# A change to a kernel

A Trainium2 kernel in raw Bass. Each change is traced through the code before it is run; then its result is given, and at the end why.

## The inputs

From the reference program:

~~~python
kernel_name = 'mk_vit_tower_d2_tok_img512_r4_47bc6d'
~~~

The reference program's inputs, by name, type and shape:

~~~text
x: float32 [128, 3, 176, 208]
L0_tok_W: float32 [128, 768]
L0_tok_b: float32 [128]
L0_tok_cls_token: float32 [1, 1, 128]
L0_tok_pos_emb: float32 [1, 144, 1]
L0_attn_ln_w: float32 [128]
L0_attn_ln_b: float32 [128]
L0_attn_in_proj_w: float32 [768, 128]
L0_attn_in_proj_b: float32 [768]
L0_attn_conv_w: float32 [256, 1, 4]
L0_attn_conv_b: float32 [256]
L0_attn_delta_w: float32 [256, 128]
L0_attn_delta_b: float32 [256]
L0_attn_state_mix: float32 [256]
L0_attn_skip_scale: float32 [256]
L0_attn_out_proj_w: float32 [128, 256]
L0_attn_out_proj_b: float32 [128]
L0_ffn_mr_w: float32 [3, 128, 128]
L0_ffn_mr_b: float32 [3, 128]
L0_ffn_mv_w: float32 [3, 128, 128]
L0_ffn_mv_b: float32 [3, 128]
L0_ffn_mv_alpha: float32 [3]
L0_ffn_gate_w: float32 [128, 8]
L0_ffn_gate_b: float32 [8]
L0_ffn_e_w1: float32 [8, 128, 512]
L0_ffn_e_b1: float32 [8, 512]
L0_ffn_e_w2: float32 [8, 512, 128]
L0_ffn_e_b2: float32 [8, 128]
L0_ffn_ln1_g: float32 [128]
L0_ffn_ln1_b: float32 [128]
L0_ffn_ln2_g: float32 [128]
L0_ffn_ln2_b: float32 [128]
L0_ffn_ln3_g: float32 [128]
L0_ffn_ln3_b: float32 [128]
L1_attn_w_qkv: float32 [128, 384]
L1_attn_b_qkv: float32 [384]
L1_attn_w_out: float32 [128, 128]
L1_attn_b_out: float32 [128]
L1_ffn_Wg: float32 [128, 16]
L1_ffn_bg: float32 [16]
L1_ffn_We: float32 [16, 128, 128]
L1_ffn_be: float32 [16, 128]
~~~

## The kernel

This version passes the check below. Parts that the changes do not touch are left out, as marked.

~~~python
from contextlib import ExitStack
import numpy as np
import concourse.bass as bass
from concourse import mybir
F32 = mybir.dt.float32
I32 = mybir.dt.int32
ALU = mybir.AluOpType
ACT = mybir.ActivationFunctionType
AX_X = mybir.AxisListType.X
D = 128
PATCH = 16
CHANNELS = 3
KC = CHANNELS * PATCH * PATCH // 128
GW, GH = 176 // PATCH, 208 // PATCH
NPATCH = GW * GH
S = NPATCH + 1
IMGS = 4
T = IMGS * S
T2 = T // 2
G = 96
NG = T // G
E = 8
FF = 512
FC = FF // 128
BLK = 512
CB = BLK // 128
HEADS = 8
HD = D // HEADS
WIN = 32
QB = 16
NQB = S // QB
KW = 96
KPAD = 224
NWIN = (NQB + 1) // 2
UB = 4
NU = IMGS * NQB // UB
E2 = 16
EPS = 1e-5
NEG = -1e30
COLS = {}
# ... lines 41 to 45 left out
NCOLS = sum(n for _, n in COLS.values())
ROWS = {}
for _name, _n in (("pos", S), ("alpha", 3), ("gate_b", E), ("bg", E2)):
    ROWS[_name] = (sum(n for _, n in ROWS.values()), _n)
NROWS = sum(n for _, n in ROWS.values())
def sizes(images):
    tokens = images * S
    region = -(-tokens // BLK) * BLK + BLK
    blocks = (2 * tokens + E * (BLK - 1)) // BLK
    blocks += blocks % 2
    return tokens, region, blocks
# ... lines 57 to 97 left out
def build(nc, images, a):
    tokens, REGION, NB = sizes(images)
    ITERS = images // (2 * IMGS)
    cw, _ = const_tiles()
    rw, _ = const_rows(images)
    KMAX = rw["kblk"][1]
    assert S % QB == 0 and S % 4 == 0 and T % G == 0 and IMGS * NQB % UB == 0
    with ExitStack() as ctx:
        def sem(name):
            return ctx.enter_context(nc.semaphore(name))
        def sems(name):
            return [sem(f"{name}{s}") for s in range(2)]
        def sb(name, shape, dt=F32, where=ctx):
            return where.enter_context(nc.sbuf_tensor(name, shape, dt))
        expert_in = nc.dram_tensor("expert_in", (E * REGION + BLK, D), F32, kind="Internal").ap()
        expert_out = nc.dram_tensor("expert_out", (NB * BLK, D), F32, kind="Internal").ap()
        h1_dram = nc.dram_tensor("h1_dram", (128, tokens), F32, kind="Internal").ap()
        x2_dram = nc.dram_tensor("x2_dram", (128, tokens), F32, kind="Internal").ap()
        P = [[ctx.enter_context(nc.psum_tensor(f"psum{s}{k}", [128, 2, 512], F32)) for k in range(2)]
             for s in range(2)]
        def pv(s, k):
            return P[s][k][:, :, 0:T2]
        def two(ap):
            return ap.rearrange("p (g n) -> p g n", g=2)
        def four(ap):
            return ap.rearrange("p (m n) -> p m n", m=IMGS)
        def two_two(ap):
            return ap.rearrange("p (g m) n -> p g m n", g=2)
        def pv4(s, k):
            return pv(s, k).rearrange("p g (m n) -> p g m n", m=2)
        cst = sb("cst", [128, sum(n for _, n in cw.values())])
        crow = sb("crow", [128, sum(n for _, n in rw.values())])
        col = sb("col", [128, NCOLS])
        row = sb("row", [128, NROWS])
        def C(name):
            o, n = cw[name]
            return cst[:, o:o + n]
        def R(name):
            o, n = rw[name]
            return crow[:, o:o + n]
        def V(name, k=0):
            o, n = COLS[name]
            return col[:, o + k:o + k + 1]
        def RR(name):
            o, n = ROWS[name]
            return row[:, o:o + n]
        slots = sb("slots", [G, ITERS * 4 * NG])
        weights = sb("weights", [G, ITERS * 4 * NG])
        out_rows = sb("out_rows", [G, ITERS * 4 * NG])
        chosen = sb("chosen", [G, E])
        table = sb("table", [1, 2 * NB], I32)
        tails = sb("tails", [1, E], I32)
        loaded = sem("loaded")
        prep = sem("prep")
        prep_act = sem("prep_act")
        prep_pe = sem("prep_pe")
        consts_ready = sem("consts_ready")
        centered, squared, variance = sems("centered"), sems("squared"), sems("variance")
        logvar, rstd, normed = sems("logvar"), sems("rstd"), sems("normed")
        def ln_pe(pe, s, src, k):
            for g in range(2):
                last = nc.tensor.matmul(P[s][1][:, g, 0:T2], C("center"), two(src)[:, g, :], start=True, stop=True)
            last.then_inc(centered[s], 1)
        def ln_pe_var(pe, s, sq, k):
            pe.wait_ge(squared[s], k + 1)
            for g in range(2):
                last = nc.tensor.matmul(P[s][0][:, g, 0:T2], C("mean"), two(sq)[:, g, :], start=True, stop=True)
            last.then_inc(variance[s], 1)
        def ln_act_square(act, s, sq, k):
            act.wait_ge(centered[s], k + 1)
            nc.scalar.activation(two(sq), pv(s, 1), ACT.Square).then_inc(squared[s], 1)
        def ln_act_rstd(act, s, r, k, kr):
            act.wait_ge(variance[s], k + 1)
            nc.scalar.activation(two(r), pv(s, 0), ACT.Ln, bias=eps_col[:, 0:1]).then_inc(logvar[s], 1)
            act.wait_ge(logvar[s], kr + 1)
            nc.scalar.activation(r, r, ACT.Exp, scale=-0.5).then_inc(rstd[s], 1)
        eps_col = sb("eps_col", [128, 2])
        mem_a = ExitStack()
        w_tok = sb("w_tok", [128, KC, D], F32, mem_a)
        w_in = sb("w_in", [128, 8, 128], F32, mem_a)
        w_out = sb("w_out", [128, 2, D], F32, mem_a)
        w_mr = sb("w_mr", [128, 3, D], F32, mem_a)
        w_mv = sb("w_mv", [128, 3, D], F32, mem_a)
        w_gate = sb("w_gate", [128, E], F32, mem_a)
        in_bias = sb("in_bias", [128, 8], F32, mem_a)
        in_half = sb("in_half", [128, 8], F32, mem_a)
        taps = sb("taps", [128, 8], F32, mem_a)
        conv_b = sb("conv_b", [128, 2], F32, mem_a)
        decay = sb("decay", [128, 2], F32, mem_a)
# ... lines 187 to 190 left out
        def pair(name, shape, dt=F32, where=None):
            return [sb(f"{name}{s}", shape, dt, where or mem_a) for s in range(2)]
# ... lines 193 to 209 left out
        DELTA, DRIVE, PROJ, GATE = (0, 1), (2, 3), (4, 5), (6, 7)
        x_landed, tok_done, embedded = sems("x_landed"), sems("tok_done"), sems("embedded")
        res_done = sems("res_done")
        unit_done, unit_act = sems("unit_done"), sems("unit_act")
        delta_step = sems("delta_step")
        mix_step = sems("mix_step")
        out_done, h1_ready, h1_stored = sems("out_done"), sems("h1_ready"), sems("h1_stored")
        ffn_step, mr_done = sems("ffn_step"), sems("mr_done")
        mv_done, gelu_done = sems("mv_done"), sems("gelu_done")
        x2_stored, logits_done = sems("x2_stored"), sems("logits_done")
        turned, rows_ready, route_step = sems("turned"), sems("rows_ready"), sems("route_step")
        wexp_done, rank_done, slots_ready, scattered = (sems("wexp_done"), sems("rank_done"), sems("slots_ready"),
                                                        sems("scattered"))
        chosen_new = sem("chosen_new")
        LNA = 4
        RSA = LNA + 1
        MIX = 11
        FFN = 11
        x0, x1, view = xn1, xn2, [[unit[s][u] for u in (0, 1, 2)] for s in range(2)]
        pre = rb
        def a_range(i, s):
            return bass.DynSlice((2 * i + s) * T, T)
        def a_sync(sp):
            for dst, src in ((cst, "cst"), (crow, "crow"), (col, "col"), (row, "row"), (w_tok, "w_tok"),
                             (w_in, "w_in"), (w_out, "w_out"), (w_mr, "w_mr"), (w_mv, "w_mv"), (w_gate, "w_gate")):
                src = a[src]
                if src.shape[0] == 1:
                    src = src.to_broadcast([128, src.shape[1]])
                sp.dma_start(dst[:], src).then_inc(loaded, 16)
            with sp.Fori(0, ITERS) as i:
                for s in range(2):
                    sp.wait_ge(tok_done[s], i)
                    sp.dma_start(xin[s][:], a["x"][bass.DynSlice(2 * i + s, 1)].rearrange("o p k n -> (o p) k n")
                                 ).then_inc(x_landed[s], 16)
                for s in range(2):
                    sp.wait_ge(h1_ready[s], i + 1)
                    sp.dma_start(h1_dram[:, a_range(i, s)], h1[s][:]).then_inc(h1_stored[s], 16)
                for s in range(2):
                    sp.wait_ge(ffn_step[s], FFN * i + 11)
                    sp.dma_start(x2_dram[:, a_range(i, s)], x2[s][:]).then_inc(x2_stored[s], 16)
            for s in range(2):
                sp.wait_ge(h1_stored[s], 16 * ITERS)
                sp.wait_ge(x2_stored[s], 16 * ITERS)
        NLOADS = 10
        def a_prep_vector(v):
            n = [0]
            def step(ins):
                n[0] += 1
                ins.then_inc(prep, 1)
            def settle():
                v.wait_ge(prep, n[0])
            step(v.memset(eps_col[:, 0:1], EPS))
            step(v.memset(eps_col[:, 1:2], EPS * EPS))
            step(v.memset(chosen[:], 0.0))
            for s in range(2):
                for c in range(2):
                    step(v.memset(pj[s][c][:], 0.0))
            v.wait_ge(loaded, 16 * NLOADS)
            v.wait_ge(prep_pe, 1)
            step(v.tensor_scalar(w_in[:], w_in[:], V("ln_w"), None, ALU.mult))
            o, _ = COLS["in_b"]
            step(v.tensor_tensor(in_bias[:], P[0][0][:, 0, 0:8], col[:, o:o + 8], ALU.add))
            settle()
            step(v.tensor_scalar(in_half[:], in_bias[:], 0.5, None, ALU.mult))
            for c in range(2):
                o, _ = COLS["conv_w"]
                step(v.tensor_scalar(taps[:, 4 * c:4 * c + 4], col[:, o + 4 * c:o + 4 * c + 4], V("skip", c), None,
                                     ALU.mult))
# ... lines 278 to 307 left out
        def a_prep_scalar(act):
            act.wait_ge(loaded, 16 * NLOADS)
            o, _ = COLS["state_mix"]
            nc.scalar.activation(decay[:], col[:, o:o + 2], ACT.Tanh, scale=0.5).then_inc(prep_act, 1)
            act.wait_ge(consts_ready, 1)
            nc.scalar.activation(alpha[:], alpha[:], ACT.Exp).then_inc(prep_act, 1)
        def a_prep_tensor(pe):
            pe.wait_ge(loaded, 16 * NLOADS)
            for u in range(8):
                last = nc.tensor.matmul(P[0][0][:, 0, u:u + 1], w_in[:, u, :], V("ln_b"), start=True, stop=True)
            last.then_inc(prep_pe, 1)
        def a_tensor(pe):
            a_prep_tensor(pe)
            pe.wait_ge(consts_ready, 2)
            with pe.Fori(0, ITERS) as i:
                for s in range(2):
                    pe.wait_ge(x_landed[s], 16 * i + 16)
                    pe.wait_ge(slots_ready[s], i)
                    for g in range(2):
                        for k in range(KC):
                            last = nc.tensor.matmul(P[s][0][:, g, 0:2 * NPATCH], w_tok[:, k, :],
                                                    xin[s][:, k, g * 2 * NPATCH:(g + 1) * 2 * NPATCH],
                                                    start=(k == 0), stop=(k == KC - 1))
                    last.then_inc(tok_done[s], 1)
                for s in range(2):
                    pe.wait_ge(embedded[s], 2 * i + 2)
# ... lines 334 to 337 left out
                for u in range(8):
                    for s in range(2):
                        if u == 0:
                            pe.wait_ge(normed[s], 2 * i + 2)
                        if u >= 2:
                            pe.wait_ge(unit_act[s], 8 * i + u - 1)
                        for g in range(2):
                            last = nc.tensor.matmul(P[s][u % 2][:, g, 0:T2], w_in[:, u, :], two(xn2[s][:])[:, g, :],
                                                    start=True, stop=True)
                        last.then_inc(unit_done[s], 1)
                for s in range(2):
                    pe.wait_ge(mix_step[s], 2 * MIX * (i + 1))
                    pe.wait_ge(unit_act[s], 8 * i + 8)
                    for g in range(2):
                        for c in range(2):
# ... lines 353 to 355 left out
                for s in range(2):
                    pe.wait_ge(h1_ready[s], i + 1)
                    ln_pe(pe, s, h1[s][:], LNA * i + 1)
                for s in range(2):
                    ln_pe_var(pe, s, sq[s][:], LNA * i + 1)
                for s in range(2):
                    pe.wait_ge(ffn_step[s], FFN * i + 3)
                    for g in range(2):
                        dst = P[s][0][:, g, 0:T2]
# ... lines 365 to 370 left out
                for s in range(2):
                    pe.wait_ge(ffn_step[s], FFN * i + 4)
                    ln_pe(pe, s, pre[s][:], LNA * i + 2)
                for s in range(2):
                    ln_pe_var(pe, s, sq[s][:], LNA * i + 2)
                for k in range(3):
                    for s in range(2):
                        if k == 0:
                            pe.wait_ge(ffn_step[s], FFN * i + 6)
                        if k == 2:
                            pe.wait_ge(gelu_done[s], 3 * i + 1)
# ... lines 382 to 385 left out
                for s in range(2):
                    pe.wait_ge(ffn_step[s], FFN * i + 9)
                    ln_pe(pe, s, pre[s][:], LNA * i + 3)
                for s in range(2):
                    ln_pe_var(pe, s, sq[s][:], LNA * i + 3)
                for s in range(2):
                    pe.wait_ge(ffn_step[s], FFN * i + 11)
                    for g in range(NG):
                        last = nc.tensor.matmul(P[s][0][0:G, 0, g * E:(g + 1) * E], x2[s][:, g * G:(g + 1) * G],
# ... lines 395 to 404 left out
                    nc.tensor.matmul(dst, C("before")[0:G, :], picks[s][:], start=True, stop=False)
# ... lines 406 to 411 left out
        ROUTE = 25
        def a_scalar(act):
# ... lines 414 to 416 left out
            with act.Fori(0, ITERS) as i:
# ... lines 418 to 428 left out
                for u in range(8):
                    for s in range(2):
# ... lines 431 to 435 left out
                        if u in PROJ:
                            ins = nc.scalar.activation(two(zproj[s][u - PROJ[0]][:]), pv(s, u % 2), ACT.Identity,
                                                       bias=in_bias[:, u:u + 1])
                        ins.then_inc(unit_act[s], 1)
                act.preload_act_table_set("natural_log_exp_and_others")
                for n in (1, 2):
# ... lines 442 to 464 left out
        def a_vector(v):
            a_prep_vector(v)
            with v.Fori(0, ITERS) as i:
                for s in range(2):
                    v.wait_ge(tok_done[s], i + 1)
                    for g in range(2):
                        v.tensor_tensor(four(h0[s][:])[:, 2 * g:2 * g + 2, 1:S],
# ... lines 472 to 479 left out
                for c in range(2):
                    for s in range(2):
                        v.wait_ge(unit_act[s], 8 * i + PROJ[c] + 1)
                        v.scalar_tensor_tensor(out=pj[s][c][:, :, 3:], in0=four(unit[s][PROJ[c]][:]), scalar=1.0,
                                               in1=four(zproj[s][c][:]), op0=ALU.add, op1=ALU.mult
# ... lines 485 to 496 left out
                    for s in range(2):
                        v.wait_ge(delta_step[s], 4 * i + 2 * c + 2)
                        for m in range(IMGS):
                            v.tensor_tensor_scan(four(unit[s][DRIVE[c]][:])[:, m, :],
                                                 decay[:, c:c + 1].to_broadcast([128, S]),
                                                 four(unit[s][DELTA[c]][:])[:, m, :], 0.0, ALU.mult, ALU.add
                                                 ).then_inc(mix_step[s], 1)
                    for s in range(2):
# ... lines 505 to 507 left out
                    for s in range(2):
                        v.wait_ge(mix_step[s], MIX * (2 * i + c) + 6 + IMGS)
                        v.wait_ge(unit_act[s], 8 * i + GATE[c] + 1)
                        v.scalar_tensor_tensor(out=acc[s][c][:], in0=unit[s][GATE[c]][:], scalar=1.0,
                                               in1=acc[s][c][:], op0=ALU.add, op1=ALU.mult).then_inc(mix_step[s], 1)
                for s in range(2):
# ... lines 514 to 516 left out
                    v.scalar_tensor_tensor(out=two(h1[s][:]), in0=pv(s, 0), scalar=V("out_b"), in1=two(res[s][:]),
                                           op0=ALU.add, op1=ALU.add).then_inc(h1_ready[s], 1)
                for s in range(2):
                    v.wait_ge(rstd[s], RSA * i + 3)
                    v.tensor_tensor(two(x0[s][:]), pv(s, 1), two(ra[s][:]), ALU.mult).then_inc(ffn_step[s], 1)
                for s in range(2):
                    v.wait_ge(ffn_step[s], FFN * i + 1)
                    p2 = x0[s][:].rearrange("p (n k) -> p n k", k=2)
                    v.tensor_tensor(pool2[s][:], p2[:, :, 0], p2[:, :, 1], ALU.add).then_inc(ffn_step[s], 1)
                for s in range(2):
                    v.wait_ge(ffn_step[s], FFN * i + 2)
                    p4 = pool2[s][:].rearrange("p (n k) -> p n k", k=2)
                    v.tensor_tensor(pool4[s][:], p4[:, :, 0], p4[:, :, 1], ALU.add).then_inc(ffn_step[s], 1)
                for s in range(2):
                    v.wait_ge(mr_done[s], i + 1)
                    v.scalar_tensor_tensor(out=two(pre[s][:]), in0=pv(s, 0), scalar=mr_bias[:, 0:1],
                                           in1=two(x0[s][:]), op0=ALU.add, op1=ALU.add).then_inc(ffn_step[s], 1)
                for s in range(2):
                    v.wait_ge(rstd[s], RSA * i + 4)
                    v.scalar_tensor_tensor(out=two(x1[s][:]), in0=pv(s, 1), scalar=V("ln1_g"), in1=two(ra[s][:]),
                                           op0=ALU.mult, op1=ALU.mult).then_inc(ffn_step[s], 1)
                for s in range(2):
                    v.wait_ge(ffn_step[s], FFN * i + 5)
                    v.tensor_scalar(x1[s][:], x1[s][:], V("ln1_b"), None, ALU.add).then_inc(ffn_step[s], 1)
                for k in range(3):
                    for s in range(2):
                        v.wait_ge(gelu_done[s], 3 * i + k + 1)
                        if k:
                            v.wait_ge(ffn_step[s], FFN * i + 6 + k)
                        v.scalar_tensor_tensor(out=pre[s][:], in0=view[s][k][:], scalar=alpha[:, k:k + 1],
                                               in1=(pre if k else x1)[s][:], op0=ALU.mult, op1=ALU.add
                                               ).then_inc(ffn_step[s], 1)
                for s in range(2):
                    v.wait_ge(rstd[s], RSA * i + 5)
                    v.wait_ge(x2_stored[s], 16 * i)
                    v.scalar_tensor_tensor(out=two(x2[s][:]), in0=pv(s, 1), scalar=V("ln2_g"), in1=two(ra[s][:]),
                                           op0=ALU.mult, op1=ALU.mult).then_inc(ffn_step[s], 1)
                for s in range(2):
                    v.wait_ge(ffn_step[s], FFN * i + 10)
                    v.tensor_scalar(x2[s][:], x2[s][:], V("ln2_b"), None, ALU.add).then_inc(ffn_step[s], 1)
                a_route(v, i)
        def a_route(v, i):
            def over_e(ap):
                return ap.unsqueeze(2).to_broadcast([G, NG, E])
            rev = R("rev")[0:G, :].unsqueeze(1).to_broadcast([G, NG, E])
            done = [[0, 0]]
            def both(make):
                n = done[0][0]
                for s in range(2):
                    if n:
                        v.wait_ge(route_step[s], ROUTE * i + n)
                    make(s).then_inc(route_step[s], 1)
                done[0][0] += 1
# ... lines 570 to 590 left out
            def at(tile, s, choice):
                return tile[:, bass.DynSlice(i * 4 * NG + s * 2 * NG + choice * NG, NG)]
            both(lambda s: v.reciprocal(wsum[s][:], wsum[s][:]))
            both(lambda s: v.tensor_copy(at(weights, s, 0), wsum[s][:]))
            both(lambda s: v.tensor_tensor(at(weights, s, 1), wexp[s][:], wsum[s][:], ALU.mult))
            for s in range(2):
                v.wait_ge(rank_done[s], i + 1)
                v.wait_ge(chosen_new, 2 * i + s)
                v.wait_ge(route_step[s], ROUTE * i + 19)
                v.tensor_tensor(chosen[:], chosen[:], newly[s][:], ALU.add).then_inc(chosen_new, 1)
                v.tensor_tensor(cand[s][:], P[s][0][0:G, 1, 0:NG * E].rearrange("p (g e) -> p g e", e=E),
                                R("first")[0:G, :].unsqueeze(1).to_broadcast([G, NG, E]), ALU.add
                                ).then_inc(route_step[s], 1)
            done[0][0] = 20
            for choice, pick in ((0, pick1), (1, pick2)):
                both(lambda s: v.tensor_tensor(logit[s][:], cand[s][:], pick[s][:], ALU.mult))
                both(lambda s: v.tensor_reduce(slot[s][:, choice * NG:(choice + 1) * NG], logit[s][:], AX_X,
                                               ALU.add))
            both(lambda s: v.tensor_copy(slots[:, bass.DynSlice(i * 4 * NG + s * 2 * NG, 2 * NG)], slot[s][:]))
            assert done[0][0] == ROUTE
            for s in range(2):
                v.wait_ge(scattered[s], 16 * 2 * NG * i)
                v.tensor_copy(slot_i[s][:], slot[s][:]).then_inc(slots_ready[s], 1)
        def a_pool(pool):
            with pool.Fori(0, ITERS) as i:
                for s in range(2):
                    pool.wait_ge(embedded[s], 2 * i + 2)
                    pool.wait_ge(normed[s], 2 * i + 1)
                    pool.tensor_tensor(res[s][:], h0[s][:], xn1[s][:], ALU.add).then_inc(res_done[s], 1)
                for c in range(2):
                    for s in range(2):
                        pool.wait_ge(unit_act[s], 8 * i + DELTA[c] + 1)
                        pool.tensor_scalar(unit[s][DELTA[c]][:], unit[s][DELTA[c]][:], 1.0, 2e-4, ALU.add, ALU.max
                                           ).then_inc(delta_step[s], 1)
                    for s in range(2):
                        pool.wait_ge(unit_act[s], 8 * i + DRIVE[c] + 1)
                        pool.wait_ge(delta_step[s], 4 * i + 2 * c + 1)
                        pool.tensor_tensor(unit[s][DELTA[c]][:], unit[s][DELTA[c]][:], unit[s][DRIVE[c]][:], ALU.mult
                                           ).then_inc(delta_step[s], 1)
                for s in range(2):
                    pool.wait_ge(rows_ready[s], 2 * i + 2)
                    pool.wait_ge(slots_ready[s], i + 1)
                    for choice in range(2):
                        for g in range(NG):
                            n = choice * NG + g
                            pool.indirect_dma_start(
                                out=expert_in[:, :],
                                out_offset=bass.IndirectOffsetOnAxis(ap=slot_i[s][:, n:n + 1], axis=0),
                                in_=rows[s][:, g, :], in_offset=None).then_inc(scattered[s], 16)
            for s in range(2):
                pool.wait_ge(scattered[s], 16 * 2 * NG * ITERS)
        mem_a.close()
        mem_b = ExitStack()
        WCOLS = FF + FC * D + FC + 1
        w_blk = pair("w_blk", [128, WCOLS], F32, mem_b)
        rows_in, rows_out = pair("rows_in", [128, CB, D], F32, mem_b), pair("rows_out", [128, CB, D], F32, mem_b)
        x_t, y_t = pair("x_t", [128, BLK], F32, mem_b), pair("y_t", [128, BLK], F32, mem_b)
        hid = pair("hid", [128, FC, BLK], F32, mem_b)
        zeros = sb("zeros", [128, CB * D], F32, mem_b)
        count = sb("count", [128, E], F32, mem_b)
        nblk, ends, ones_e = (sb("nblk", [128, E], F32, mem_b), sb("ends", [128, E], F32, mem_b),
                              sb("ones_e", [128, E], F32, mem_b))
        over = sb("over", [128, E, KMAX], F32, mem_b)
        past = sb("past", [1, NB, E], F32, mem_b)
        blk_e, blk_done = sb("blk_e", [1, NB], F32, mem_b), sb("blk_done", [1, NB], F32, mem_b)
        shift = sb("shift", [128, E], F32, mem_b)
        moved = sb("moved", [G, ITERS * 4 * NG], F32, mem_b)
        count_done, table_step, table_ready = sem("count_done"), sem("table_step"), sem("table_ready")
        out_rows_step, zero_filled = sem("out_rows_step"), sem("zero_filled")
        w_landed, r_landed, block_stored = sems("w_landed"), sems("r_landed"), sems("block_stored")
        in_turned, xt_ready, hid_done, hid_ready = (sems("in_turned"), sems("xt_ready"), sems("hid_done"),
                                                    sems("hid_ready"))
        y_done, yt_ready, out_turned, rows_out_ready = (sems("y_done"), sems("yt_ready"), sems("out_turned"),
                                                        sems("rows_out_ready"))
        TB = [P[s][0][:, 0, :] for s in range(2)]
        HB = [[P[s][0][:, 1, :], P[s][1][:, 0, :]] for s in range(2)]
        YB = [P[s][1][:, 1, :] for s in range(2)]
        def b_sync(sp):
            sp.wait_ge(table_ready, 1)
            for s in range(2):
                sp.wait_ge(scattered[s], 16 * 2 * NG * ITERS)
            for e in range(E + 1):
                if e < E:
                    n = sp.value_load(tails[0:1, e:e + 1], min_val=0, max_val=tokens)
                    at = bass.DynSlice(n + e * REGION, BLK)
                else:
                    at = slice(E * REGION, E * REGION + BLK)
                sp.dma_start(expert_in[at, :].rearrange("(p c) d -> p (c d)", c=CB), zeros[:]
                             ).then_inc(zero_filled, 16)
            sp.wait_ge(zero_filled, 16 * (E + 1))
            def load(n, s, k, first):
                if not first:
                    sp.wait_ge(yt_ready[s], k)
                e = sp.value_load(table[0:1, bass.DynSlice(NB + n, 1)], min_val=0, max_val=E - 1)
                sp.dma_start(w_blk[s][:], a["w_exp"][bass.DynSlice(e * 128, 128), :]).then_inc(w_landed[s], 16)
                r = sp.value_load(table[0:1, bass.DynSlice(n, 1)], min_val=0, max_val=E * REGION)
                sp.dma_start(rows_in[s][:].rearrange("p c d -> p (c d)"),
                             expert_in[bass.DynSlice(r, BLK), :].rearrange("(p c) d -> p (c d)", c=CB)
                             ).then_inc(r_landed[s], 16)
            def store(n, s, k):
                sp.wait_ge(rows_out_ready[s], k + 1)
                sp.dma_start(expert_out[bass.DynSlice(n * BLK, BLK), :].rearrange("(p c) d -> p (c d)", c=CB),
                             rows_out[s][:].rearrange("p c d -> p (c d)")).then_inc(block_stored[s], 16)
            for s in range(2):
                load(s, s, 0, True)
            with sp.Fori(1, NB // 2) as i:
                for s in range(2):
                    load(2 * i + s, s, i, False)
                    store(2 * i + s - 2, s, i - 1)
            for s in range(2):
                store(NB - 2 + s, s, NB // 2 - 1)
            for s in range(2):
                sp.wait_ge(block_stored[s], 16 * (NB // 2))
        def b_tensor(pe):
            pe.wait_ge(chosen_new, 2 * ITERS)
            for s in range(2):
                pe.wait_ge(rows_ready[s], 2 * ITERS)
                pe.wait_ge(slots_ready[s], ITERS)
            nc.tensor.matmul(YB[0][:, 0:E], C("ones")[0:G, :], chosen[:], start=True, stop=True).then_inc(count_done, 1)
            def turn_in(s, k):
                pe.wait_ge(r_landed[s], 16 * k + 16)
                for c in range(CB):
                    last = nc.tensor.transpose(TB[s][:, c * 128:(c + 1) * 128], rows_in[s][:, c, :], C("ident"))
                last.then_inc(in_turned[s], 1)
            def hidden(s, k, c):
                if c == 0:
                    pe.wait_ge(w_landed[s], 16 * k + 16)
                    pe.wait_ge(xt_ready[s], k + 1)
                if c >= 2:
                    pe.wait_ge(hid_ready[s], FC * k + c - 1)
                nc.tensor.matmul(HB[s][c % 2], w_blk[s][:, c * 128:(c + 1) * 128], x_t[s][:], start=True, stop=True
                                 ).then_inc(hid_done[s], 1)
            def outputs(s, k):
                for c in range(FC):
                    pe.wait_ge(hid_ready[s], FC * k + c + 1)
                    last = nc.tensor.matmul(YB[s], w_blk[s][:, FF + c * D:FF + (c + 1) * D], hid[s][:, c, :],
                                            start=(c == 0), stop=(c == FC - 1))
                last.then_inc(y_done[s], 1)
            def turn_out(s, k):
                pe.wait_ge(yt_ready[s], k + 1)
                for c in range(CB):
                    last = nc.tensor.transpose(TB[s][:, c * 128:(c + 1) * 128], y_t[s][:, c * 128:(c + 1) * 128],
                                               C("ident"))
                last.then_inc(out_turned[s], 1)
            def block(s, k, first=False, final=False):
                hidden(s, k, 0)
                hidden(s, k, 1)
                if not first:
                    turn_out(1 - s, k - 1 + s)
                hidden(s, k, 2)
                hidden(s, k, 3)
                if not final:
                    if not first:
                        pe.wait_ge(rows_out_ready[1 - s], k + s)
                    turn_in(1 - s, k + s)
                outputs(s, k)
# ... lines 747 to 756 left out
        def b_scalar(act):
            act.preload_act_table(ACT.Gelu_apprx_tanh)
            with act.Fori(0, NB // 2) as i:
                for s in range(2):
                    for c in range(FC):
                        act.wait_ge(hid_done[s], FC * i + c + 1)
                        if c == 0:
                            act.wait_ge(y_done[s], i)
                        nc.scalar.activation(hid[s][:, c, :], HB[s][c % 2], ACT.Gelu_apprx_tanh,
                                             bias=w_blk[s][:, FF + FC * D + c:FF + FC * D + c + 1]
                                             ).then_inc(hid_ready[s], 1)
        def b_vector(v):
            n = [0]
            def chain(ins):
                n[0] += 1
                ins.then_inc(table_step, 1)
                v.wait_ge(table_step, n[0])
# ... lines 774 to 803 left out
            def take_in(s, k):
                v.wait_ge(in_turned[s], k + 1)
                v.tensor_copy(x_t[s][:], TB[s]).then_inc(xt_ready[s], 1)
            def block(s, k, first=False, final=False):
                if not first:
                    v.wait_ge(out_turned[1 - s], k + s)
                    v.wait_ge(block_stored[1 - s], 16 * (k - 1 + s))
                    v.tensor_copy(rows_out[1 - s][:].rearrange("p c d -> p (c d)"), TB[1 - s]
                                  ).then_inc(rows_out_ready[1 - s], 1)
                if not final:
                    take_in(1 - s, k + s)
                v.wait_ge(y_done[s], k + 1)
                v.tensor_scalar(y_t[s][:], YB[s], w_blk[s][:, WCOLS - 1:WCOLS], None, ALU.add
                                ).then_inc(yt_ready[s], 1)
            take_in(0, 0)
            block(0, 0, first=True)
# ... lines 820 to 826 left out
            v.wait_ge(block_stored[1], 16 * (NB // 2 - 1))
            v.tensor_copy(rows_out[1][:].rearrange("p c d -> p (c d)"), TB[1]).then_inc(rows_out_ready[1], 1)
        mem_b.close()
        mem_c = ExitStack()
        def pair_c(name, shape, dt=F32):
            return pair(name, shape, dt, mem_c)
# ... lines 833 to 851 left out
        l16, c16, p16 = (pair_c("l16", [1, IMGS, E2]), pair_c("c16", [1, IMGS, E2]), pair_c("p16", [1, IMGS, E2]))
        m16, b16, g16 = pair_c("m16", [1, IMGS]), pair_c("b16", [1, IMGS]), pair_c("g16", [1, IMGS])
        pick_i = pair_c("pick_i", [1, IMGS], I32)
        gate_bc = pair_c("gate_bc", [128, IMGS])
        wsel = pair_c("wsel", [128, IMGS, D + 1])
        outs = pair_c("outs", [128, T])
        loaded_c, c_ready = sem("loaded_c"), sem("c_ready")
        h_landed, choice_step, gathered = sems("h_landed"), sems("choice_step"), sems("gathered")
        moe_done, trunk_step = sems("moe_done"), sems("trunk_step")
        qk_done, qk_ready = sems("qk_done"), sems("qk_ready")
        val_done, val_ready, qdiag_ready = sems("val_done"), sems("val_ready"), sems("qdiag_ready")
        scores_done, soft_step, ex_ready = sems("scores_done"), sems("soft_step"), sems("ex_ready")
        ext_done, ext_ready, pv_done, own_ready = sems("ext_done"), sems("ext_ready"), sems("pv_done"), sems("own_ready")
        heads_done, att_ready, proj_done = sems("heads_done"), sems("att_ready"), sems("proj_done")
        tail_step, router_pe, pick_step, pick_exp = (sems("tail_step"), sems("router_pe"), sems("pick_step"),
                                                     sems("pick_exp"))
        gate_ready, wsel_landed = sems("gate_ready"), sems("wsel_landed")
        last_done, out_step, out_stored = sems("last_done"), sems("out_step"), sems("out_stored")
        LNC = 3
        LN0 = LNA * ITERS
        RS0 = RSA * ITERS
        TRUNK = 4
        TAIL = 4
        SOFT = 6
        def c_sync(sp):
            for dst, src in ((w_qkv, "w_qkv"), (w_att, "w_att"), (w_g, "w_g")):
                sp.dma_start(dst[:], a[src]).then_inc(loaded_c, 16)
            with sp.Fori(0, ITERS) as i:
                for s in range(2):
                    sp.wait_ge(trunk_step[s], TRUNK * i)
                    sp.dma_start(h1c[s][:], h1_dram[:, a_range(i, s)]).then_inc(h_landed[s], 16)
                    sp.dma_start(x2c[s][:], x2_dram[:, a_range(i, s)]).then_inc(h_landed[s], 16)
                for s in range(2):
                    sp.wait_ge(pick_step[s], PICK * (i + 1))
                    sp.wait_ge(out_step[s], (IMGS + 1) * i)
                    for m in range(IMGS):
                        e = sp.value_load(pick_i[s][0:1, m:m + 1], min_val=0, max_val=E2 - 1)
                        sp.dma_start(wsel[s][:, m, :], a["w_last"][bass.DynSlice(e * 128, 128), :]
                                     ).then_inc(wsel_landed[s], 16)
                for s in range(2):
                    sp.wait_ge(out_step[s], (IMGS + 1) * (i + 1))
                    sp.dma_start(a["out"][:, a_range(i, s)], outs[s][:]).then_inc(out_stored[s], 16)
            for s in range(2):
                sp.wait_ge(out_stored[s], 16 * ITERS)
        def c_pool(pool):
            for s in range(2):
                pool.wait_ge(block_stored[s], 16 * (NB // 2))
            with pool.Fori(0, ITERS) as i:
                for s in range(2):
                    pool.wait_ge(choice_step[s], 2 * i + 1)
                    pool.wait_ge(moe_done[s], i)
                    for n in range(2 * NG):
                        pool.indirect_dma_start(
                            out=ycho[s][:, n, :], out_offset=None, in_=expert_out[:, :],
                            in_offset=bass.IndirectOffsetOnAxis(ap=place[s][:, n:n + 1], axis=0)
                        ).then_inc(gathered[s], 16)
                for u in range(NU):
                    for s in range(2):
                        if u == 0:
                            pool.wait_ge(qk_ready[s], 2 * i + 1)
                        if u >= 2:
                            pool.wait_ge(scores_done[s], NU * i + u - 1)
                        pool.tensor_tensor(
                            qdiag[s][u % 2][:],
                            qs[s][:, u * UB * QB:(u + 1) * UB * QB].rearrange("p (b q) -> p b q", b=UB).unsqueeze(2)
                            .to_broadcast([128, UB, HEADS, QB]),
                            C("head_rows").unsqueeze(1).unsqueeze(3).to_broadcast([128, UB, HEADS, QB]),
                            ALU.mult).then_inc(qdiag_ready[s], 1)
        def c_tensor(pe):
            pe.wait_ge(c_ready, 1)
            for s in range(2):
                pe.wait_ge(rows_out_ready[s], NB // 2)
            with pe.Fori(0, ITERS) as i:
                for s in range(2):
                    pe.wait_ge(gathered[s], 16 * 2 * NG * (i + 1))
                    pe.wait_ge(choice_step[s], 2 * i + 2)
                    pe.wait_ge(gate_ready[s], i)
                    for g in range(NG):
                        dst = P[s][0][:, g // 3, (g % 3) * G:(g % 3 + 1) * G]
                        for choice in range(2):
                            n = choice * NG + g
                            last = nc.tensor.matmul(dst, ycho[s][:, n, :], wdiag[s][:, n, :],
                                                    start=(choice == 0), stop=(choice == 1))
                    last.then_inc(moe_done[s], 1)
                for s in range(2):
                    pe.wait_ge(trunk_step[s], TRUNK * i + 1)
                    pe.wait_ge(out_step[s], (IMGS + 1) * i)
                    ln_pe(pe, s, prec[s][:], LN0 + LNC * i)
                for s in range(2):
                    ln_pe_var(pe, s, sqc[s][:], LN0 + LNC * i)
                for s in range(2):
                    pe.wait_ge(trunk_step[s], TRUNK * i + 3)
                    ln_pe(pe, s, h2[s][:], LN0 + LNC * i + 1)
                for s in range(2):
                    ln_pe_var(pe, s, sqc[s][:], LN0 + LNC * i + 1)
                for k in range(2):
                    for s in range(2):
                        if k == 0:
                            pe.wait_ge(trunk_step[s], TRUNK * i + 4)
                        for g in range(2):
                            last = nc.tensor.matmul(
# ... lines 953 to 1032 left out
                for s in range(2):
                    pe.wait_ge(pick_step[s], PICK * (i + 1))
                    nc.tensor.matmul(P[s][0][:, 0, 128:128 + IMGS], C("ones")[0:1, :], g16[s][:],
                                     start=True, stop=True).then_inc(router_pe[s], 1)
# ... lines 1037 to 1042 left out
        PICK = 12
        def c_scalar(act):
            act.preload_act_table_set("natural_log_exp_and_others")
            act.wait_ge(c_ready, 1)
            with act.Fori(0, ITERS) as i:
# ... lines 1048 to 1081 left out
                for s in range(2):
                    act.wait_ge(pick_step[s], PICK * i + 9)
                    nc.scalar.activation(p16[s][:], l16[s][:], ACT.Exp).then_inc(pick_exp[s], 1)
        def c_vector(v):
# ... lines 1086 to 1092 left out
            with v.Fori(0, ITERS) as i:
# ... lines 1094 to 1097 left out
                for s in range(2):
                    w = weights[:, bass.DynSlice(i * 4 * NG + s * 2 * NG, 2 * NG)]
                    v.wait_ge(moe_done[s], i)
                    v.tensor_tensor(wdiag[s][:], C("ident")[0:G, 0:G].unsqueeze(1).to_broadcast([G, 2 * NG, G]),
                                    w.unsqueeze(2).to_broadcast([G, 2 * NG, G]), ALU.mult).then_inc(choice_step[s], 1)
                for s in range(2):
                    v.wait_ge(moe_done[s], i + 1)
                    v.wait_ge(h_landed[s], 32 * i + 32)
                    v.tensor_tensor(two(prec[s][:]), pv(s, 0), two(x2c[s][:]), ALU.add).then_inc(trunk_step[s], 1)
                for s in range(2):
                    v.wait_ge(rstd[s], RS0 + LNC * i + 1)
                    v.scalar_tensor_tensor(out=two(xm[s][:]), in0=pv(s, 1), scalar=V("ln3_g"), in1=two(rc[s][:]),
                                           op0=ALU.mult, op1=ALU.mult).then_inc(trunk_step[s], 1)
                for s in range(2):
                    v.wait_ge(trunk_step[s], TRUNK * i + 2)
                    v.scalar_tensor_tensor(out=h2[s][:], in0=xm[s][:], scalar=V("ln3_b"), in1=h1c[s][:],
                                           op0=ALU.add, op1=ALU.add).then_inc(trunk_step[s], 1)
                for s in range(2):
                    v.wait_ge(rstd[s], RS0 + LNC * i + 2)
                    v.tensor_tensor(two_two(xpad[s][:])[:, :, :, WIN:WIN + S], pv4(s, 1),
                                    two(rc[s][:]).rearrange("p g (m n) -> p g m n", m=2), ALU.mult
                                    ).then_inc(trunk_step[s], 1)
                for u in range(NU):
                    k = NU * i + u
# ... lines 1122 to 1171 left out
                for s in range(2):
# ... lines 1173 to 1175 left out
                    for m in range(IMGS):
                        v.tensor_scalar(four(outs[s][:])[:, m, :], P[s][1][:, m // 2, (m % 2) * S:(m % 2 + 1) * S],
                                        wsel[s][:, m, D:D + 1], gate_bc[s][:, m:m + 1], ALU.add, ALU.mult
                                        ).then_inc(out_step[s], 1)
                for s in range(2):
                    v.wait_ge(out_step[s], (IMGS + 1) * i + IMGS)
                    v.tensor_tensor(outs[s][:], outs[s][:], h3[s][:], ALU.add).then_inc(out_step[s], 1)
        def c_pick(v, i):
            done = [0]
            def over(ap):
                return ap.unsqueeze(2).to_broadcast([1, IMGS, E2])
            def both(make):
                for s in range(2):
                    if done[0]:
                        v.wait_ge(pick_step[s], PICK * i + done[0])
                    make(s).then_inc(pick_step[s], 1)
                done[0] += 1
            for s in range(2):
# ... lines 1194 to 1213 left out
            both(lambda s: v.tensor_copy(g16[s][:], b16[s][:]))
            assert done[0] == PICK
        mem_c.close()
        block = ctx.enter_context(nc.Block())
        @block.sync
        def _(sp):
            a_sync(sp)
            b_sync(sp)
            c_sync(sp)
        @block.gpsimd
        def _(pool):
            a_pool(pool)
            c_pool(pool)
        @block.scalar
        def _(act):
            a_scalar(act)
            b_scalar(act)
            c_scalar(act)
        @block.vector
        def _(v):
            a_vector(v)
            b_vector(v)
            c_vector(v)
        @block.tensor
        def _(pe):
            a_tensor(pe)
            b_tensor(pe)
            c_tensor(pe)
def kernel(**inputs):
# ... lines 1243 to 1247 left out
    def chunks(w, n):
        return w.reshape(n, 128)
# ... lines 1250 to 1288 left out
    a = {k: nc.dram_tensor(f"{k}_in", v.shape, mybir.dt.from_np(v.dtype), kind="ExternalInput").ap()
         for k, v in arrays.items()}
    a["out"] = nc.dram_tensor("out", (128, images * S), F32, kind="ExternalOutput").ap()
# ... lines 1292 to 1296 left out
~~~

## The check

Each version is built for the chip and then run in the instruction-level simulator with its race detector on. The run must end, and the outputs must be finite and agree with the reference within bounds. A version can fail by a data race, a semaphore race, a deadlock, NaN or inf, wrong values, a read of memory that it has not written, or a refusal by the build. The simulator fills memory that was never written with NaN and refuses most reads of bytes that still belong to an earlier tile. The race detector takes semaphore waits and drains, with what follows from them, as order. Queue order serves between TensorE's matmuls and transposes, except in the row-tile case below; on another engine it does not order a compute instruction's write after an earlier compute instruction's read, whatever the distance. It also counts as data races, when nothing orders them, two engines on one PSUM bank and 32-partition quadrant, reads included; two matmuls from different row tiles of one tiling mode into one bank and quadrant; and two Pool instructions in which different Q7 cores both read or both write the same 16 partitions, the cores being counted from each operand's start partition. A wait on an engine's compute instruction covers its earlier compute instructions. Most reads of SBUF or PSUM bytes last written under another tensor's name are refused, padding included.

## Change 1, to the kernel above

~~~diff
--- before.py
+++ after.py
@@ -154,6 +154,9 @@
         consts_ready = sem("consts_ready")
         centered, squared, variance = sems("centered"), sems("squared"), sems("variance")
         logvar, rstd, normed = sems("logvar"), sems("rstd"), sems("normed")
+        def hold(eng, s, value):
+            eng.wait_ge(s, value)
+            eng.wait_ge(loaded, 16 * NLOADS)
         def ln_pe(pe, s, src, k):
             for g in range(2):
                 last = nc.tensor.matmul(P[s][1][:, g, 0:T2], C("center"), two(src)[:, g, :], start=True, stop=True)
@@ -238,14 +241,14 @@
                 sp.dma_start(dst[:], src).then_inc(loaded, 16)
             with sp.Fori(0, ITERS) as i:
                 for s in range(2):
-                    sp.wait_ge(tok_done[s], i)
+                    hold(sp, tok_done[s], i)
                     sp.dma_start(xin[s][:], a["x"][bass.DynSlice(2 * i + s, 1)].rearrange("o p k n -> (o p) k n")
                                  ).then_inc(x_landed[s], 16)
                 for s in range(2):
-                    sp.wait_ge(h1_ready[s], i + 1)
+                    hold(sp, h1_ready[s], i + 1)
                     sp.dma_start(h1_dram[:, a_range(i, s)], h1[s][:]).then_inc(h1_stored[s], 16)
                 for s in range(2):
-                    sp.wait_ge(ffn_step[s], FFN * i + 11)
+                    hold(sp, ffn_step[s], FFN * i + 11)
                     sp.dma_start(x2_dram[:, a_range(i, s)], x2[s][:]).then_inc(x2_stored[s], 16)
             for s in range(2):
                 sp.wait_ge(h1_stored[s], 16 * ITERS)
@@ -619,7 +622,7 @@
                     pool.tensor_tensor(res[s][:], h0[s][:], xn1[s][:], ALU.add).then_inc(res_done[s], 1)
                 for c in range(2):
                     for s in range(2):
-                        pool.wait_ge(unit_act[s], 8 * i + DELTA[c] + 1)
+                        hold(pool, unit_act[s], 8 * i + DELTA[c] + 1)
                         pool.tensor_scalar(unit[s][DELTA[c]][:], unit[s][DELTA[c]][:], 1.0, 2e-4, ALU.add, ALU.max
                                            ).then_inc(delta_step[s], 1)
                     for s in range(2):
@@ -629,7 +632,7 @@
                                            ).then_inc(delta_step[s], 1)
                 for s in range(2):
                     pool.wait_ge(rows_ready[s], 2 * i + 2)
-                    pool.wait_ge(slots_ready[s], i + 1)
+                    hold(pool, slots_ready[s], i + 1)
                     for choice in range(2):
                         for g in range(NG):
                             n = choice * NG + g
@@ -680,7 +683,7 @@
             sp.wait_ge(zero_filled, 16 * (E + 1))
             def load(n, s, k, first):
                 if not first:
-                    sp.wait_ge(yt_ready[s], k)
+                    hold(sp, yt_ready[s], k)
                 e = sp.value_load(table[0:1, bass.DynSlice(NB + n, 1)], min_val=0, max_val=E - 1)
                 sp.dma_start(w_blk[s][:], a["w_exp"][bass.DynSlice(e * 128, 128), :]).then_inc(w_landed[s], 16)
                 r = sp.value_load(table[0:1, bass.DynSlice(n, 1)], min_val=0, max_val=E * REGION)
@@ -688,7 +691,7 @@
                              expert_in[bass.DynSlice(r, BLK), :].rearrange("(p c) d -> p (c d)", c=CB)
                              ).then_inc(r_landed[s], 16)
             def store(n, s, k):
-                sp.wait_ge(rows_out_ready[s], k + 1)
+                hold(sp, rows_out_ready[s], k + 1)
                 sp.dma_start(expert_out[bass.DynSlice(n * BLK, BLK), :].rearrange("(p c) d -> p (c d)", c=CB),
                              rows_out[s][:].rearrange("p c d -> p (c d)")).then_inc(block_stored[s], 16)
             for s in range(2):
@@ -878,18 +881,18 @@
                 sp.dma_start(dst[:], a[src]).then_inc(loaded_c, 16)
             with sp.Fori(0, ITERS) as i:
                 for s in range(2):
-                    sp.wait_ge(trunk_step[s], TRUNK * i)
+                    hold(sp, trunk_step[s], TRUNK * i)
                     sp.dma_start(h1c[s][:], h1_dram[:, a_range(i, s)]).then_inc(h_landed[s], 16)
                     sp.dma_start(x2c[s][:], x2_dram[:, a_range(i, s)]).then_inc(h_landed[s], 16)
                 for s in range(2):
-                    sp.wait_ge(pick_step[s], PICK * (i + 1))
-                    sp.wait_ge(out_step[s], (IMGS + 1) * i)
+                    hold(sp, pick_step[s], PICK * (i + 1))
+                    hold(sp, out_step[s], (IMGS + 1) * i)
                     for m in range(IMGS):
                         e = sp.value_load(pick_i[s][0:1, m:m + 1], min_val=0, max_val=E2 - 1)
                         sp.dma_start(wsel[s][:, m, :], a["w_last"][bass.DynSlice(e * 128, 128), :]
                                      ).then_inc(wsel_landed[s], 16)
                 for s in range(2):
-                    sp.wait_ge(out_step[s], (IMGS + 1) * (i + 1))
+                    hold(sp, out_step[s], (IMGS + 1) * (i + 1))
                     sp.dma_start(a["out"][:, a_range(i, s)], outs[s][:]).then_inc(out_stored[s], 16)
             for s in range(2):
                 sp.wait_ge(out_stored[s], 16 * ITERS)
@@ -899,7 +902,7 @@
             with pool.Fori(0, ITERS) as i:
                 for s in range(2):
                     pool.wait_ge(choice_step[s], 2 * i + 1)
-                    pool.wait_ge(moe_done[s], i)
+                    hold(pool, moe_done[s], i)
                     for n in range(2 * NG):
                         pool.indirect_dma_start(
                             out=ycho[s][:, n, :], out_offset=None, in_=expert_out[:, :],
~~~

### Trace

1. The diff, hunk by hunk.
   - New local function `hold(eng, s, value)`: it issues `eng.wait_ge(s, value)`, then `eng.wait_ge(loaded, 16 * NLOADS)`.
   - `a_sync`: the waits on `tok_done[s]`, `h1_ready[s]` and `ffn_step[s]` go through `hold` on SP.
   - `a_pool`: the waits on `unit_act[s]` (DELTA) and `slots_ready[s]` go through `hold` on Pool.
   - `b_sync`: the waits on `yt_ready[s]` in `load` and `rows_out_ready[s]` in `store`.
   - `c_sync`: the waits on `trunk_step[s]`, `pick_step[s]`, and `out_step[s]` twice.
   - `c_pool`: the wait on `moe_done[s]`.
   - No buffer, bank, shape, index, DMA or increment is altered.

2. Do the names inside `hold` resolve? `loaded = sem("loaded")` comes a few lines above the new function. `NLOADS = 10` stands later in `build`, after `a_sync`, but `hold` is only called from `a_sync`, `b_sync`, `c_sync`, `a_pool` and `c_pool`. Those are called in the `@block.sync` and `@block.gpsimd` bodies at the end of `build`. By then the closure variable is bound. The parameter `s` hides nothing that the body needs: the callers pass `tok_done[s]` and the like, already indexed. The name resolution holds.

3. Are the original waits kept? For each replaced line, the semaphore and value are compared:
   - `tok_done[s], i`; `h1_ready[s], i + 1`; `ffn_step[s], FFN * i + 11`.
   - `unit_act[s], 8 * i + DELTA[c] + 1`; `slots_ready[s], i + 1`.
   - `yt_ready[s], k`; `rows_out_ready[s], k + 1`.
   - `trunk_step[s], TRUNK * i`; `pick_step[s], PICK * (i + 1)`; `out_step[s], (IMGS + 1) * i` and `(IMGS + 1) * (i + 1)`; `moe_done[s], i`.
   
   All equal the removed text, and the first line of `hold` issues the wait on the same engine at the same place. No wait is lost, so every order that the earlier version had remains.

4. Can `loaded` reach the waited value? The value is 16 * 10 = 160. The tuple in `a_sync` holds `cst, crow, col, row, w_tok, w_in, w_out, w_mr, w_mv, w_gate`, which is ten entries, each with `.then_inc(loaded, 16)`. The total is 10 * 16 = 160, exactly the threshold. The loads of `c_sync` count on `loaded_c`, `h_landed` and `wsel_landed`, those of `b_sync` on `w_landed` and `r_landed`, and its writes of `zeros` on `zero_filled`. No printed line clears or lowers `loaded`. Once it is at 160 it stays met.

5. Could SP block itself, since SP issues the very DMAs it now waits for? On trip i=0, s=0, SP has issued all ten `dma_start` before entering `Fori`. It passes `tok_done[0] >= 0` at once and then stands at `loaded >= 160`. Those ten DMAs wait for nothing: each is a copy from an input tensor into a fresh buffer, issued with no wait before it. The Trainium skill's DMA page says that the engines themselves do not wait on semaphores, only the issuing sequencer does. All ten therefore complete while SP stands, and the wait opens. The only effect is that the first `x_landed` DMA is issued after the constants have landed. PE needs those constants anyway: `a_prep_tensor` begins with `pe.wait_ge(loaded, 16 * NLOADS)`.

6. Does that later issue of the first `xin` load make a cycle? PE waits for `x_landed[s] >= 16`; ACT's `a_prep_scalar` and Vector's `a_prep_vector` wait for `loaded` themselves and, in the printed lines, for `prep`, `prep_pe` and `consts_ready`. None of those is needed by the ten loads. For s=1 and for i=1 up to ITERS-1 the wait is already met. No edge runs back to the ten loads.

7. Could Pool block? At i=0, c=0, s=0 Pool waits `unit_act[0] >= 1`, then `loaded >= 160`. The first is met only after ACT has processed PE's unit 0, which follows PE's own wait on `loaded`. The second is thus already true. In the scatter, `rows_ready[s] >= 2`, `slots_ready[s] >= 1` and `loaded >= 160` stand in turn; again the last is met. In `c_pool`, at i=0, `choice_step >= 1`, `moe_done >= 0`, `loaded >= 160`: all long after. On the middle and last trips nothing changes.

8. Is the new wait a semaphore race, that is, one that different increments can meet? Intermediate values of a semaphore shared by ten DMAs would be ambiguous: the Trainium skill warns that sharing one between DMAs in flight lets partial completions fill a lower threshold. Here the threshold is the whole sum of 160, so all ten full increments must have arrived. There is no eleventh increment in the printed text that could stand in for one. With no clear, no reset is unordered against the wait. That suspicion fails on the count in step 4.

9. `b_sync`, by hand. `load(s, s, 0, True)` skips `hold`. In `Fori(1, NB // 2)`, i=1, s=0: `yt_ready[0] >= 1`, `loaded >= 160`, then the value loads and DMAs; then `store(0, 0, 0)` with `rows_out_ready[0] >= 1`, `loaded >= 160`. The final `store(NB - 2 + s, s, NB // 2 - 1)` waits for NB // 2, a plain number. All of it follows the complete first part on SP, where the wait on `loaded` passed. Order between load and store on SP is as before, so the pipeline's dependencies are unaltered.

10. `c_sync` has four waits in a row before `wsel`: `pick_step`, `loaded`, `out_step`, `loaded`. Is a run of waits legal? The base has three in a row at the head of PE's `c_tensor` loop (`gathered`, `choice_step`, `gate_ready`) and on Vector (`rank_done`, `chosen_new`, `route_step`). Each call is a separate wait on the sequencer with a constant threshold, which needs no register. The semaphore count is unchanged at this point, since `hold` creates none.

11. Could a data race arise from the shifted timing? Only waits were added, so the set of ordered pairs can only grow. The ordered reuse of `xin`, `h1`, `x2`, `slot_i`, `ycho`, `wsel` and `outs` keeps its waits by step 3. SBUF and PSUM allocation is untouched, so no new name is read and no bank gets a new accessor. The left-out lines contain no part of the diff and are not judged.

12. Weighing: the riskiest addition is SP's wait at i=0 on its own ten loads, the only one not trivially met. It is closed by the ten `.then_inc(loaded, 16)` issued before the loop without any wait, summing to exactly 160. No fault was found; the forecast is that the version ends, with unchanged values.

Verdict before the run: it passes the check (chance of passing: 97 in 100).

### Result

The version passed the check.

## Why change 1 passed

A near version failed with a semaphore race:

~~~text
SemaphoreRace: SP (I-3827) waits for semaphore $100 loaded >= 16, which can be met by SP (I-52) (incremented it to 16) and also by SP (I-61) (incremented it to 160): on hardware the wait may pass after either.
~~~

From that version to this one:

~~~diff
--- before.py
+++ after.py
@@ -157,5 +157,5 @@
         def hold(eng, s, value):
             eng.wait_ge(s, value)
-            eng.wait_ge(loaded, 16)
+            eng.wait_ge(loaded, 16 * NLOADS)
         def ln_pe(pe, s, src, k):
             for g in range(2):
~~~

The added wait could most easily break on its threshold. `loaded` is shared by ten DMAs: `a_sync` issues ten `sp.dma_start(dst[:], src).then_inc(loaded, 16)`, and no printed line puts a wait between them. No printed line increments or clears `loaded` elsewhere. `eng.wait_ge(loaded, 16 * NLOADS)` with `NLOADS = 10` asks for 160, the whole sum, so it is met only when every one of the ten has completed.

The near version asked for 16. The message says that wait, I-3827 on SP, can be met by I-52 (to 16) and also by I-61 (to 160), so it does not tell which load landed. Ids I-52 to I-61 are ten instructions, likely the ten loads. Which `hold` call is I-3827 is not named. The two versions differ only in that threshold line.

The rule comes from the message. The Trainium skill's DMA page agrees: where DMAs in flight share a semaphore, a lower count can be filled by another's partial completions.

Nothing else changes. Each `hold` issues the old wait with its old value first. On the first trip SP waits on loads already issued, and none of them needs a later SP instruction. Whether the near version would give wrong data on a chip was not run; no buffer is printed as depending on that extra wait.

The trace in hindsight. Step 8 decided it, on the count in step 4: ten increments of 16, threshold 160, no other increment or clear in the printed text. Step 5 rightly closed SP waiting on its own loads, and step 3 the kept waits. The pass settles, in the simulator, the doubts about a hang and about a semaphore race on `loaded`. One clause of step 10 is false: in the run before `wsel` only the `loaded` waits have a constant threshold, while `PICK * (i + 1)` and `(IMGS + 1) * i` follow the loop variable, as they did before the change; the verdict does not rest on it. Step 11 set the left-out lines aside because the diff does not touch them.

To carry over. When a change adds a wait on a semaphore that several DMAs in flight increment, check that the threshold equals the sum of the increments it is meant to count, that every other increment is ordered after the wait or after the counted ones, and that none of the counted ones can be issued only after that wait; here SP has issued all ten before its first such wait, and Pool issues none of them.
